# A change to a kernel

A Trainium2 kernel in raw Bass. Each change is traced through the code before it is run; then its result is given, and at the end why.

## The inputs

From the reference program:

~~~python
kernel_name = 'mk_lm_tower_d1_tok_ids1024_r4_27d7bc'
~~~

The reference program's inputs, by name, type and shape:

~~~text
x: int32 [16, 512]
L0_tok_emb_0: float32 [5000, 256]
L0_tok_proj_0: float32 [256, 256]
L0_tok_emb_1: float32 [5000, 64]
L0_tok_proj_1: float32 [256, 64]
L0_tok_emb_2: float32 [15000, 16]
L0_tok_proj_2: float32 [256, 16]
L0_tok_emb_3: float32 [7000, 4]
L0_tok_proj_3: float32 [256, 4]
L0_attn_ln1_w: float32 [256]
L0_attn_ln1_b: float32 [256]
L0_attn_Wqk: float32 [64, 256]
L0_attn_bqk: float32 [64]
L0_attn_Wv: float32 [512, 256]
L0_attn_bv: float32 [512]
L0_attn_Wg: float32 [512, 256]
L0_attn_bg: float32 [512]
L0_attn_Wo: float32 [256, 512]
L0_attn_bo: float32 [256]
L0_attn_ln2_w: float32 [256]
L0_attn_ln2_b: float32 [256]
L0_attn_gamma: float32 [4, 64]
L0_attn_beta: float32 [4, 64]
L0_attn_pos_emb: float32 [65]
L0_ffn_w_router: float32 [256]
L0_ffn_W1: float32 [256, 1024]
L0_ffn_b1: float32 [1024]
L0_ffn_W2: float32 [1024, 256]
L0_ffn_b2: float32 [256]
~~~

## The kernel

This version passes the check below. Parts that the changes do not touch are left out, as marked.

~~~python
from contextlib import ExitStack
import numpy as np
import concourse.bass as bass
from concourse import mybir
ALU = mybir.AluOpType
ACT = mybir.ActivationFunctionType
AX = mybir.AxisListType
F32 = mybir.dt.float32
F32R = mybir.dt.float32r
I32 = mybir.dt.int32
P = 128
BATCHES, SEQ = 16, 512
TILES = SEQ // P
# ... lines 14 to 17 left out
D, DC = 256, 2
QK, GROUP, MAX_REL = 64, 64, 32
H, HC = 512, 4
# ... lines 21 to 30 stand in the diff
    ctx = ExitStack()
    with ctx:
        def sb(name, shape, dt=F32):
            return ctx.enter_context(nc.sbuf_tensor(name, shape, dt))
        def sem(name):
            return ctx.enter_context(nc.semaphore(name))
# ... lines 37 to 44 left out
        w_2 = pair("w_2", [P, FC, D])
# ... lines 46 to 50 left out
        early = sb("early", [P, n - sum(w for _, w in LATE)])
        late = sb("late", [P, sum(w for _, w in LATE)])
        def const(name):
# ... lines 54 to 60 stand in the diff
        rel_row = sb("rel_row", [1, 2 * GROUP])
        pos_row = sb("pos_row", [1, MAX_REL + 1])
        bv_rows, bo_rows, b2_rows = (sb(name, [P, 512], F32R) for name in ("bv_rows", "bo_rows", "b2_rows"))
        ones = sb("ones", [P, P], F32R)
        all_rows = sb("all_rows", [P, 3, D])
        ln2w_all, ln2b_all, router_all = (all_rows[:, i, :] for i in range(3))
# ... lines 67 to 75 left out
        zT = pair("zT", [P, DC, SEQ])
# ... lines 77 to 82 left out
        gate = sb("gate", [P, HC, SEQ])
        qk_act = gate[:, 0:2, :]
        x2 = gate[:, 2:4, :].rearrange("p a (b d) -> p (a b) d", d=D)
        scaled = sb("scaled", [P, 2, SEQ])
        heads = sb("heads", [P, 2, SEQ])
# ... lines 88 to 91 left out
        lq = [sb(name, [P, SEQ], F32R) for name in ("lq_hi_hi", "lq_hi_lo")]
        v_or_gated = pair("v_or_gated", [P, HC, SEQ])
# ... lines 94 to 97 left out
        sel = sb("sel", [P, SLOT_TILES, REC])
        junk = sb("junk", [P, SEQ])
# ... lines 100 to 106 stand in the diff
        ys = pair("ys", [P, DC, TOP])
        act = sb("act", [P, 2, 2 * TOP])
        hid = pair("hid", [P, FC // 2, 2 * TOP])
        final = sb("final", [P, SLOT_TILES, D])
        ps = ctx.enter_context(nc.psum_tensor("ps", [P, 8, 512], F32))
        rel_dram = nc.dram_tensor("rel_scratch", [GROUP, 2 * GROUP], F32, kind="Internal").ap()
        by_rank = nc.dram_tensor("by_rank", [SEQ, REC], F32, kind="Internal").ap()
# ... lines 114 to 118 left out
        for name, per in dict(
# ... lines 120 to 122 left out
            z=4, zT_ps=4, zT_hi=2, zT_lo=2,
            qk_ps=1, qk=3, scaled=4, rope=6, lq_hi=3, lq_lo=1,
            v_ps=4, v=4, v_hi=4, v_lo=4, gate_ps=4, gate=4,
# ... lines 126 to 132 stand in the diff
            PER[name] = per
            sems[name] = sem("s_" + name)
        gathered = [sem(f"s_gathered{t}") for t in range(TILES)]
        s_stored = sem("s_stored")
        s_scattered = sem("s_scattered")
        s_sel = sem("s_sel")
        s_final_put = sem("s_final_put")
        s_token_rows = sem("s_token_rows")
        s_const = sem("s_const")
# ... lines 142 to 147 stand in the diff
        s_cast = sem("s_cast")
        s_pool_set = sem("s_pool_set")
        s_set = sem("s_set")
        s_stage = {k: sem("s_stage_" + k) for k in ("proj", "qk", "v", "g", "o", "w1", "w2")}
        s_raw_used = sem("s_raw_used")
        s_scaled = sem("s_wscaled")
        s_bias = sem("s_bias")
        s_whi = sem("s_whi")
        s_wlo = sem("s_wlo")
        def after(eng, name, b, k=None):
            per = PER[name]
            k = per - 1 if k is None else k
            if isinstance(b, int) and b < 0:
                return
            eng.wait_ge(sems[name], b * per + (k + 1))
# ... lines 163 to 182 left out
        def done(ins, name):
            ins.then_inc(sems[name], 1)
# ... lines 185 to 204 left out
        def tok(t):
            return slice(P * t, P * t + P)
        def half(t):
            return slice(D * (t % 2), D * (t % 2) + D)
# ... lines 209 to 212 left out
        raw_o = sel[:, :, :].rearrange("p k n -> p (k n)")[:, 0:HC * D].rearrange("p (c n) -> p c n", c=HC)
        rec_flat = rec[:, :, :].rearrange("p t n -> p (t n)")
# ... lines 215 to 220 stand in the diff
        N_CONST = 16 * 5
        block = ctx.enter_context(nc.Block())
        @block.sync
        def _(sp):
            sp.dma_start(ids[:, 0:BATCHES * TILES], a["ids"]).then_inc(s_ids, 16)
# ... lines 226 to 231 stand in the diff
                sp.dma_start(dst, a[src]).then_inc(s_const, 16)
            sp.dma_start(raw_v, a["w_v"]).then_inc(s_stage["v"], 16)
            sp.dma_start(raw_g, a["w_g"]).then_inc(s_stage["g"], 16)
            sp.dma_start(all_rows[:, :, :].rearrange("p a n -> p (a n)"), a["rows"].partition_broadcast(P)).then_inc(s_const, 16)
            sp.dma_start(late[:, :], a["late"]).then_inc(s_const, 16)
            sp.dma_start(raw_o, a["w_o"]).then_inc(s_stage["o"], 16)
            for c in range(DC):
                sp.dma_start(raw_1[c], a["w_w1"][:, c:c + 1, :]).then_inc(s_stage["w1"], 16)
            sp.wait_ge(s_rel_row, 3)
            sp.dma_start(rel_dram, rel_row[0:1, :].unsqueeze(1).to_broadcast([1, GROUP, 2 * GROUP])).then_inc(s_rel_dram, 16)
            sp.wait_ge(s_rel_dram, 16)
            for g in range(2):
                rows_back = bass.AP(rel_dram.tensor, GROUP - 1, [[2 * GROUP - 1, GROUP], [1, GROUP]])
                sp.dma_start(rel_bias[GROUP * g:GROUP * g + GROUP, :], rows_back).then_inc(s_rel, 16)
            sp.wait_ge(s_wlo, SPLIT["w1"])
            for i in range(2):
                sp.dma_start(raw_2[i], a["w_w2"][:, bass.ts(i, FC // 2), :]).then_inc(s_stage["w2"], 16)
            def store_base(b):
                after(sp, "base", b)
                sp.dma_start(out[bass.ds(b * SEQ, SEQ), :].rearrange("(t p) d -> p t d", p=P), base).then_inc(s_stored, 16)
            def load_selected(b):
# ... lines 253 to 255 left out
                apart(sp, *waits)
                sp.dma_start(sel[:, :, :], by_rank[0:TOP, :].rearrange("(k p) n -> p k n", p=P)).then_inc(s_sel, 16)
            store_base(0)
            load_selected(0)
            with sp.Fori(1, BATCHES) as b:
                store_base(b)
                load_selected(b)
            sp.wait_ge(s_stored, 16 * BATCHES)
            sp.wait_ge(s_final_put, 16 * SLOT_TILES * BATCHES)
        @block.gpsimd
        def _(pool):
# ... lines 267 to 310 left out
            def scatter(b):
                after(pool, "base", b)
                after(pool, "slot", b)
                after(pool, "weight", b)
                done(pool.tensor_copy(rec[:, :, TOKEN].bitcast(I32), token_rows[:, bass.ds(b * TILES, TILES)]), "token")
                after_apart(pool, ("token", b, 0))
                for t in range(TILES):
                    pool.indirect_dma_start(
                        by_rank, bass.IndirectOffsetOnAxis(ap=slot[:, t:t + 1].bitcast(mybir.dt.uint32), axis=0),
                        rec[:, t, :], None,
                    ).then_inc(s_scattered, 16)
            def put_final(b):
                apart(pool, (s_stored, (b + 1) * 16), (s_sel, (b + 1) * 16), (sems["final"], (b + 1) * SLOT_TILES))
                for k in range(SLOT_TILES):
                    pool.indirect_dma_start(
                        out, bass.IndirectOffsetOnAxis(ap=sel[:, k, TOKEN:TOKEN + 1].bitcast(mybir.dt.uint32), axis=0),
                        final[:, k, :], None,
                    ).then_inc(s_final_put, 16)
# ... lines 329 to 333 left out
            def step(b, first=False, second=False, last=False):
# ... lines 335 to 343 left out
                if not first and not second:
                    put_final(b - 2)
# ... lines 346 to 350 left out
                if last:
# ... lines 352 to 354 left out
            step(0, first=True)
            step(1, second=True)
# ... lines 357 to 365 stand in the diff
        def _(sc):
            def split_hi(k, w, raw):
# ... lines 368 to 378 left out
            def switch_table(function):
                sc.activation(table_probe[:, 1:2], table_probe[:, 0:1], function)
            def take_h(b, p):
# ... lines 382 to 384 left out
                done(sc.activation(h[:, 2 * p:2 * p + 2, :], ps[:, 1, :].rearrange("p (t n) -> p t n", t=2),
                                   ACT.Copy, scale=float(D ** 0.5)), "h")
            def make_z(b, p):
                after(sc, "shift0", b)
                for t in (2 * p, 2 * p + 1):
                    item(sc, "zT_ps", b, t - 2)
                    done(sc.activation(z[:, t % 2, :], h[:, t, :], ACT.Identity, bias=shift[0][:, t:t + 1],
                                       scale=rstd[0][:, t:t + 1]), "z")
            def make_y(b, p):
# ... lines 394 to 396 left out
                for t in (2 * p, 2 * p + 1):
                    done(sc.activation(y[:, t, :], x2[:, t, :], ACT.Identity, bias=shift[2][:, t:t + 1],
                                       scale=rstd[2][:, t:t + 1]), "y")
            def zT_hi(b, p):
                after(sc, "zT_ps", b, 2 * p + 1)
                after(sc, "gate_ps", b - 1)
                done(sc.activation(
                    zT[0][:, :, D * p:D * p + D].rearrange("p c (t x) -> p t c x", x=P),
                    ps[:, p, :].rearrange("p (t c x) -> p t c x", t=2, c=DC), ACT.Copy), "zT_hi")
            def take_qk(b):
                after(sc, "qk_ps", b)
                after(sc, "gated_lo", b - 1)
                done(sc.activation(qk_act[:, 0, :], ps[:, 0, :], ACT.Silu, bias=b_qk), "qk")
                for here, there in ((slice(0, QK), slice(QK, P)), (slice(QK, P), slice(0, QK))):
                    done(sc.activation(qk_act[here, 1, :], ps[there, 0, :], ACT.Silu, bias=b_qk[there, :]), "qk")
            def scale_heads(b, p):
                for j in range(2):
# ... lines 414 to 418 left out
                    done(sc.activation(scaled[:, j, :], qk_act[:, j, :], ACT.Identity,
                                       bias=head_bias[:, 2 * p + j:2 * p + j + 1],
                                       scale=head_gain[:, 2 * p + j:2 * p + j + 1]), "scaled")
            def take_v(b, ts):
                for t in ts:
                    after(sc, "v_ps", b, t)
                    after(sc, "out_ps", b - 1)
                    done(sc.activation(v[:, t, :], ps[:, 2 + t % 2, :], ACT.Silu), "v")
            def take_gate(b, e):
                after(sc, "gate_ps", b, e)
                if e < 2:
                    after(sc, "scaled", b)
                else:
                    after(sc, "base", b - 1)
                done(sc.activation(gate[:, e, :], ps[:, e % 2, :], ACT.Silu, bias=b_g[:, e:e + 1]), "gate")
            def take_ys(b):
                after(sc, "ys_ps", b)
                done(sc.activation(ys[0][:, :, :], ps[:, 7, :].rearrange("p (c n) -> p c n", c=DC), ACT.Copy), "ys_hi")
            def gelu(b, g):
                after(sc, "ff1_ps", b, g)
                item(sc, "hid_lo", b, g - 2)
                for f in (2 * g, 2 * g + 1):
                    done(sc.activation(act[:, g % 2, TOP * (f % 2):TOP * (f % 2) + TOP], ps[:, 5 + 2 * (g % 2), half(f)],
                                       ACT.Gelu_apprx_tanh, bias=b_1[:, f:f + 1]), "act")
            def hid_hi(b, g):
                after(sc, "act", b, 2 * g + 1)
                after(sc, "ff2_ps", b - 1, g)
                done(sc.activation(hid[0][:, g, :], act[:, g % 2, :], ACT.Copy), "hid_hi")
# ... lines 447 to 451 left out
            def v_hi(b, ts):
                for t in ts:
                    after(sc, "v", b, t)
                    after(sc, "wo_ps", b - 1)
                    done(sc.activation(v_split[0][:, t, :], v[:, t, :], ACT.Copy), "v_hi")
# ... lines 457 to 460 left out
            def lq_hi(b):
                after(sc, "rope", b, 2)
                after(sc, "out_ps", b - 1)
                for o in (lq[0][0:QK, :], lq[0][QK:P, :], lq[1][0:QK, :]):
                    done(sc.activation(o, heads[0:QK, 0, :], ACT.Copy), "lq_hi")
# ... lines 466 to 468 left out
                done(sc.activation(kv[0][:, :], ps[:, 3, :], ACT.Copy), "kv_hi")
                done(sc.activation(kv[1][QK:P, :], ps[0:QK, 3, :], ACT.Copy), "kv_hi")
# ... lines 471 to 477 stand in the diff
            rows_hi(0, 1)
            take_h(0, 0)
# ... lines 480 to 483 left out
            switch_table(ACT.Silu)
            make_z(0, 0)
            make_z(0, 1)
            zT_hi(0, 0)
            zT_hi(0, 1)
# ... lines 489 to 492 left out
            def step(b, first=False, second=False, last=False):
                more = not last
# ... lines 495 to 497 left out
                v_hi(b, (0, 1))
# ... lines 499 to 502 left out
                if first:
                    split_hi("o", w_o, raw_o)
                    sc.wait_ge(s_stage["w1"], 16 * DC)
# ... lines 506 to 513 stand in the diff
                take_gate(b, 2)
                take_lk(b)
# ... lines 516 to 522 stand in the diff
                if more:
                    rows_hi(b + 1, 1)
                gated_hi(b, 0)
                if more:
                    rows_hi(b + 1, 2)
                    take_h(b + 1, 0)
                gated_hi(b, 1)
# ... lines 530 to 540 stand in the diff
                        sc.activation(w_2[0][:, bass.ts(i, FC // 2), :], raw_2[i], ACT.Copy).then_inc(s_whi, 1)
# ... lines 542 to 565 stand in the diff
                step(b)
            step(BATCHES - 1, last=True)
# ... lines 568 to 570 left out
            take_ys(BATCHES - 1)
            for g in range(FC // 2):
                gelu(BATCHES - 1, g)
                hid_hi(BATCHES - 1, g)
        @block.vector
        def _(ve):
            ve.memset(ids[:, BATCHES * TILES:], VOCAB).then_inc(s_set, 1)
            ve.wait_ge(s_ids, 16)
            ve.tensor_scalar(ids[:, 0:BATCHES * TILES], ids[:, 0:BATCHES * TILES].bitcast(mybir.dt.uint32),
                             float(VOCAB), None, ALU.min).then_inc(s_cast, 1)
# ... lines 581 to 587 stand in the diff
            def split_half_lo(k, i, w, raw):
                ve.wait_ge(s_whi, SPLIT[k] - 1 + i)
                ve.tensor_tensor(w[1], raw, f32(w[0]), ALU.subtract).then_inc(s_wlo, 1)
            def split_row(rows_, raw, before_):
                ve.tensor_copy(rows_[0:1, :], raw).then_inc(s_bias, 1)
                ve.wait_ge(s_bias, before_ + 1)
                ve.tensor_tensor(rows_[32:33, :], raw, f32(rows_[0:1, :]), ALU.subtract).then_inc(s_bias, 1)
            def scale_weight(k, raw):
                ve.wait_ge(s_raw_used, 1 + ("qk", "g", "v").index(k))
                for c in range(DC):
                    ve.tensor_scalar(raw[:, c, :], raw[:, c, :], ln1_w[:, c:c + 1], None, ALU.mult).then_inc(s_scaled, 1)
# ... lines 599 to 604 left out
            def root_arg(i, b, scale, add):
                after(ve, f"mv{i}", b)
                after(ve, f"rstd{i}", b - 1)
                if i != 1:
                    after(ve, f"shift{i}", b - 1)
                    ve.tensor_scalar(neg_mean[i][:, :], mv[i][:, :, 0], -1.0, None, ALU.mult)
                done(ve.tensor_scalar(arg[i][:, :], mv[i][:, :, 1], scale, add, ALU.mult, ALU.add), f"arg{i}")
            def rows_lo(b, t):
                after(ve, "rows_hi", b, t)
                done(ve.tensor_tensor(rowsT[1][:, t % 2, :], ps[:, 0, 0:EC * P], f32(rowsT[0][:, t % 2, :]),
                                      ALU.subtract), "rows_lo")
# ... lines 616 to 620 left out
            def zT_lo(b, p):
                after(ve, "zT_hi", b, p)
                o = zT[1][:, :, D * p:D * p + D].rearrange("p c (t x) -> p t c x", x=P)
                hi = f32(zT[0][:, :, D * p:D * p + D]).rearrange("p c (t x) -> p t c x", x=P)
                done(ve.tensor_tensor(o, ps[:, p, :].rearrange("p (t c x) -> p t c x", t=2, c=DC), hi,
                                      ALU.subtract), "zT_lo")
            def rope(b, p):
                after(ve, "scaled", b, 2 * p)
                after(ve, "quad_ps", b - 1)
                after(ve, "lkT_ps", b - 1)
                done(ve.tensor_tensor(heads[:, p, :], scaled[:, 0, :], cos, ALU.mult), "rope")
                after(ve, "scaled", b, 2 * p + 1)
# ... lines 633 to 635 left out
            def split_lq(b):
                after(ve, "lq_hi", b)
                done(ve.tensor_tensor(lq[1][QK:P, :], heads[0:QK, 0, :], f32(lq[0][0:QK, :]), ALU.subtract), "lq_lo")
            def take_ys(b):
                after(ve, "ys_hi", b)
                done(ve.tensor_tensor(ys[1][:, :, :], ps[:, 7, :].rearrange("p (c n) -> p c n", c=DC), f32(ys[0][:, :, :]),
                                      ALU.subtract), "ys_lo")
            def split_hidden(b, g):
                after(ve, "hid_hi", b, g)
                done(ve.tensor_tensor(hid[1][:, g, :], act[:, g % 2, :], f32(hid[0][:, g, :]), ALU.subtract), "hid_lo")
            def result(b):
                after(ve, "ff2_ps", b)
                sel_loaded(ve, b)
                final_put(ve, b - 1)
                for k in range(SLOT_TILES):
                    done(ve.scalar_tensor_tensor(final[:, k, :], ps[:, 6, half(k)], sel[:, k, WEIGHT:WEIGHT + 1],
                                                 sel[:, k, D:2 * D], ALU.mult, ALU.add), "final")
            def take_lk(b):
                after(ve, "lk_hi", b)
                done(ve.tensor_tensor(lk[:, :, 1, :], ps[:, 3, 0:TILES * QK].rearrange("p (t c) -> p t c", c=QK),
                                      f32(lk[:, :, 0, :]), ALU.subtract), "lk_lo")
            def take_quad(b):
                after(ve, "quad_ps", b)
                blocks = [slice(GROUP * g, GROUP * g + GROUP) for g in range(2)]
                for g, r in enumerate(blocks):
                    done(ve.scalar_tensor_tensor(
                        pre[r, :, :], ps[r, 2, :].rearrange("p (t x) -> p t x", x=P)[:, :, r], 1.0 / GROUP,
                        rel_bias[r, :].unsqueeze(1).to_broadcast([GROUP, TILES, GROUP]), ALU.mult, ALU.add), "pre")
                after(ve, "out_ps", b - 1)
                for g, r in enumerate(blocks):
                    after(ve, "pre", b, g)
                    done(ve.scalar_tensor_tensor(attnT[r, :, r], pre[r, :, :], 0.0, pre[r, :, :],
                                                 ALU.max, ALU.mult), "attn")
            def split_kv(b):
                after(ve, "kv_hi", b)
                done(ve.tensor_tensor(kv[1][0:QK, :], ps[0:QK, 3, :], f32(kv[0][0:QK, :]), ALU.subtract), "kv_lo")
            def take_out(b, e):
                after(ve, "out_ps", b, e)
                after(ve, "gate", b, e)
                done(ve.tensor_tensor(gate[:, e, :], ps[:, 2 if e % 2 == 0 else 4, :], gate[:, e, :], ALU.mult), "prod")
                after(ve, "gated_hi", b, e)
                done(ve.tensor_tensor(gated[1][:, e, :], gate[:, e, :], f32(gated[0][:, e, :]), ALU.subtract), "gated_lo")
            def wo_stats(b, p):
                after(ve, "wo_ps", b, p)
                normal_stats(1, b, p, lambda t: ps[:, 3 + p, half(t)])
                if p == 1:
                    root_arg(1, b, 1.0, EPS)
            def tail2(b, p, between=None):
                after(ve, "rstd1", b)
                after(ve, "h_plus", b)
                for t in (2 * p, 2 * p + 1):
                    done(ve.scalar_tensor_tensor(x2[:, t, :], ps[:, 3 + p, half(t)], mv[1][:, t, 0:1], ln2w_all,
                                                 ALU.subtract, ALU.mult), "t2")
                for t in (2 * p, 2 * p + 1):
                    after(ve, "t2", b, t)
                    done(ve.scalar_tensor_tensor(x2[:, t, :], x2[:, t, :], rstd[1][:, t:t + 1], h_plus[:, t, :],
                                                 ALU.mult, ALU.add), "h2")
                if between:
                    between()
                after(ve, "h2", b, 2 * p + 1)
                normal_stats(2, b, p, lambda t: x2[:, t, :])
                if p == 1:
                    root_arg(2, b, 1.0, EPS)
            def scores(b, p):
                after(ve, "tanh", b - 1)
# ... lines 701 to 726 stand in the diff
            def make_weight(b):
                after(ve, "tanh", b)
# ... lines 729 to 736 stand in the diff
            h_stats(0, 0)
            scale_weight("qk", raw_qk)
            ve.tensor_tensor(b_qk, b_qk, ps[:, 3, 0:1], ALU.add).then_inc(s_bias, 1)
# ... lines 740 to 754 left out
            zT_lo(0, 0)
            zT_lo(0, 1)
            ve.tensor_tensor(b_g, b_g, ps[:, 4, 0:HC], ALU.add).then_inc(s_bias, 1)
# ... lines 758 to 764 stand in the diff
            ve.wait_ge(s_pool_set, 4)
            ve.wait_ge(s_rel, 16 * 2)
            def step(b, first=False, second=False, last=False):
                more = not last
                rope(b, 0)
                if first:
# ... lines 771 to 778 stand in the diff
                rope(b, 1)
# ... lines 780 to 796 stand in the diff
                take_out(b, 0)
                if more:
                    rows_lo(b + 1, 2)
                take_out(b, 1)
                if more:
# ... lines 802 to 827 stand in the diff
                tail2(b, 1)
            step(0, first=True)
            step(1, second=True)
# ... lines 831 to 841 stand in the diff
                split_hidden(BATCHES - 1, g)
            result(BATCHES - 1)
        @block.tensor
        def _(pe):
            def bias_products(k):
                pe.wait_ge(s_stage[k], 16)
                if k == "qk":
                    for c in range(DC):
                        m = pe.matmul(ps[:, 3, 0:1], raw_qk[:, c, :], ln1_b[:, c:c + 1], start=(c == 0), stop=(c == 1))
                if k == "g":
                    for e in range(HC):
                        for c in range(DC):
                            m = pe.matmul(ps[:, 4, e:e + 1], raw_g[:, c, tok(e)], ln1_b[:, c:c + 1],
                                          start=(c == 0), stop=(c == 1))
                if k == "v":
                    for c in range(DC):
                        m = pe.matmul(ps[0:1, 5, :], ln1_b[:, c:c + 1], raw_v[:, c, :], start=(c == 0), stop=(c == 1))
                m.then_inc(s_raw_used, 1)
            def rows_T(b, t):
# ... lines 861 to 865 left out
                for c in range(EC):
                    m = pe.transpose(ps[:, 0, tok(c)], rows[:, t, tok(c)], ident)
                done(m, "rowsT_ps")
            def embed_mm(b, t):
                after(pe, "rows_lo", b, t)
                if t == 0:
                    after(pe, "gate", b - 1)
                if t == 2:
                    after(pe, "h", b, 0)
                for c in range(EC):
                    m = mm3(pe, ps[:, 1, half(t)], both(rowsT, lambda x: x[:, t % 2, tok(c)]),
                            both(w_proj, lambda x: x[:, c, :]), c == 0, c == EC - 1)
                if t % 2:
                    done(m, "h_ps")
            def z_T(b, p):
                after(pe, "rows_lo", b)
                after(pe, "h", b)
                for t in (2 * p, 2 * p + 1):
                    after(pe, "z", b, t)
                    for c in range(DC):
                        m = pe.transpose(ps[:, t // 2, D * (t % 2) + P * c:D * (t % 2) + P * c + P],
                                         z[:, t % 2, tok(c)], ident)
                    done(m, "zT_ps")
# ... lines 889 to 914 left out
            def selected_T(b):
                sel_loaded(pe, b)
                after(pe, "act", b - 1)
                for c in range(DC):
                    for k in range(SLOT_TILES):
                        m = pe.transpose(ps[:, 7, TOP * c + P * k:TOP * c + P * k + P], sel[:, k, tok(c)], ident)
                done(m, "ys_ps")
            def ff1(b, g):
                if g == 0:
                    after(pe, "ys_hi", b)
                    after(pe, "ys_lo", b)
                if g >= 2:
                    after(pe, "act", b, 2 * g - 3)
                for f in (2 * g, 2 * g + 1):
                    for c in range(DC):
                        m = mm3(pe, ps[:, 5 + 2 * (g % 2), half(f)], both(w_1, lambda x: x[:, c, tok(f)]),
                                both(ys, lambda x: x[:, c, :]), c == 0, c == 1)
                done(m, "ff1_ps")
            def ff2(b, gs):
                for g in gs:
                    after(pe, "hid_lo", b, g)
                    if g == 0:
                        after(pe, "final", b - 1)
                        pe.matmul(ps[:, 6, :], ones[:, :], b2_rows[:, :], start=True, stop=False, skip_group_check=True)
                    for f in (2 * g, 2 * g + 1):
                        for k in range(SLOT_TILES):
                            slots = slice(TOP * (f % 2) + P * k, TOP * (f % 2) + P * k + P)
                            for i, j in ((0, 0), (1, 0), (0, 1)):
                                m = pe.matmul(ps[:, 6, half(k)], hid[i][:, g, slots], w_2[j][:, f, :],
                                              start=False, stop=(f == FC - 1 and j == 1),
                                              skip_group_check=True)
                    done(m, "ff2_ps")
            def quad(b):
                after(pe, "rope", b)
                after(pe, "v", b)
                for t in range(TILES):
                    m = pe.matmul(ps[:, 2, tok(t)], heads[QK:P, 1, tok(t)], heads[QK:P, 0, tok(t)],
                                  start=True, stop=True)
                done(m, "quad_ps")
                for t in range(TILES):
                    m = pe.transpose(ps[:, 3, QK * t:QK * t + QK], heads[0:QK, 1, tok(t)], ident[0:QK, 0:QK])
                done(m, "lkT_ps")
# ... lines 957 to 965 left out
            def outs(b, e):
                bank = 2 if e % 2 == 0 else 4
                if e == 1:
                    after(pe, "rank", b - 1)
                if e == 0:
                    after(pe, "kv_lo", b)
                    after(pe, "lq_lo", b)
                    after(pe, "attn", b)
                if e >= 2:
                    after(pe, "prod", b, e - 2)
                for i in range(2):
                    pe.matmul(ps[:, bank, :], kv[i][:, tok(e)], lq[i][:, :], start=(i == 0), stop=False,
                              skip_group_check=True)
                for t in range(TILES):
                    m = pe.matmul(ps[:, bank, tok(t)], v[:, t, tok(e)], attnT[:, t, :],
                                  start=False, stop=True, skip_group_check=True)
                done(m, "out_ps")
            def project(b, p):
                after(pe, "gated_lo", b)
                pe.matmul(ps[:, 3 + p, :], ones[:, :], bo_rows[:, :], start=True, stop=False, skip_group_check=True)
                for t in (2 * p, 2 * p + 1):
                    for e in range(HC):
                        m = mm3(pe, ps[:, 3 + t // 2, half(t)], both(gated, lambda x: x[:, e, tok(t)]),
                                both(w_o, lambda x: x[:, e, :]), False, e == HC - 1, shared=True)
                    if t % 2:
                        done(m, "wo_ps")
            def score_row(b):
                after(pe, "score", b)
                after(pe, "t2", b)
                for t in range(TILES):
                    m = pe.transpose(ps[:, 4, tok(t)], score[:, t:t + 1].to_broadcast([P, P]), ident)
                done(m, "srow_ps")
# ... lines 998 to 1000 left out
            pe.wait_ge(s_wlo, SPLIT["proj"])
            embed_mm(0, 0)
            rows_T(0, 1)
            bias_products("qk")
            embed_mm(0, 1)
            rows_T(0, 2)
            bias_products("g")
            embed_mm(0, 2)
            rows_T(0, 3)
            embed_mm(0, 3)
            bias_products("v")
            z_T(0, 0)
            z_T(0, 1)
            pe.wait_ge(s_wlo, SPLIT["qk"])
            def step(b, first=False, second=False, last=False):
                more = not last
# ... lines 1017 to 1029 stand in the diff
                if not first and not second:
                    ff2(b - 2, (2, 3))
                gates(b, 0)
# ... lines 1033 to 1040 stand in the diff
                kvs(b)
                if more:
                    embed_mm(b + 1, 0)
                    rows_T(b + 1, 1)
                outs(b, 0)
                if more:
                    embed_mm(b + 1, 1)
                    rows_T(b + 1, 2)
                outs(b, 1)
                if more:
# ... lines 1051 to 1060 stand in the diff
                    ff1(b - 1, 1)
                if first:
                    pe.wait_ge(s_wlo, SPLIT["o"])
                    pe.wait_ge(s_bias, 9)
# ... lines 1065 to 1083 stand in the diff
                ff1(BATCHES - 1, g)
            ff2(BATCHES - 1, range(FC // 2))
def constants():
    half = QK // 2
    inv = (np.float32(10000.0) ** (-np.arange(half, dtype=np.float32) / np.float32(half))).astype(np.float32)
    ang = (np.arange(SEQ, dtype=np.float32)[:, None] * inv[None, :]).astype(np.float32)
    sin, cos = np.sin(ang).T, np.cos(ang).T
    return {
        "cos": np.concatenate([cos] * 4).astype(np.float32),
        "sin": np.concatenate([-sin, sin, sin, -sin]).astype(np.float32),
        "ident": np.eye(P, dtype=np.float32),
        "before": (np.arange(P)[None, :] < np.arange(P)[:, None]).astype(np.float32),
    }
def kernel(**inputs):
# ... lines 1098 to 1115 left out
    def by_head(x):
        q, lq, k, lk = x
        cols = []
        for lin, quad in ((lq, q), (lk, k)):
            cols += [np.concatenate([lin, swap(quad)]), np.concatenate([swap(lin), quad])]
        return np.ascontiguousarray(np.stack(cols, 1))
    bqk = g["L0_attn_bqk"]
    columns = {
        "ln1_w": column(g["L0_attn_ln1_w"], DC),
        "ln1_b": column(g["L0_attn_ln1_b"], DC),
        "b_qk": column(np.concatenate([bqk, swap(bqk)]), 1),
        "b_g": column(g["L0_attn_bg"], HC),
        "b_1": column(g["L0_ffn_b1"], FC),
        "head_gain": by_head(g["L0_attn_gamma"]),
        "head_bias": by_head(g["L0_attn_beta"]),
        **constants(),
    }
    def side_by_side(names):
        return np.ascontiguousarray(np.concatenate([columns[name] for name, _ in names], 1))
    arrays = {
        "ids": np.ascontiguousarray(g["x"].reshape(-1, P).T),
        "token_rows": np.ascontiguousarray(np.arange(BATCHES * SEQ, dtype=np.int32).reshape(-1, P).T),
# ... lines 1138 to 1142 left out
        "w_o": rows_of(g["L0_attn_Wo"].T, HC),
        "w_w1": rows_of(g["L0_ffn_W1"], DC),
# ... lines 1145 to 1150 stand in the diff
        "rows": np.concatenate([g["L0_attn_ln2_w"], g["L0_attn_ln2_b"], g["L0_ffn_w_router"].reshape(-1)]),
        "pos": g["L0_attn_pos_emb"][:MAX_REL + 1].reshape(1, -1),
# ... lines 1153 to 1156 left out
    out = nc.dram_tensor("out_0", (BATCHES * SEQ, D), F32, kind="ExternalOutput").ap()
    build(nc, aps, out)
    r = run_bass_kernel_spmd(nc, [{"in_" + k: x for k, x in arrays.items()}], core_ids=[0])
    return r.results[0]["out_0"].reshape(BATCHES, SEQ, D)
~~~

## The check

Each version is built for the chip and then run in the instruction-level simulator with its race detector on. The run must end, and the outputs must be finite and agree with the reference within bounds. A version can fail by a data race, a semaphore race, a deadlock, NaN or inf, wrong values, a read of memory that it has not written, or a refusal by the build. The simulator fills memory that was never written with NaN and refuses most reads of bytes that still belong to an earlier tile. The race detector takes semaphore waits and drains, with what follows from them, as order. Queue order serves between TensorE's matmuls and transposes, except in the row-tile case below; on another engine it does not order a compute instruction's write after an earlier compute instruction's read, whatever the distance. It also counts as data races, when nothing orders them, two engines on one PSUM bank and 32-partition quadrant, reads included; two matmuls from different row tiles of one tiling mode into one bank and quadrant; and two Pool instructions in which different Q7 cores both read or both write the same 16 partitions, the cores being counted from each operand's start partition. A wait on an engine's compute instruction covers its earlier compute instructions. Most reads of SBUF or PSUM bytes last written under another tensor's name are refused, padding included.

## Change 1, to the kernel above

~~~diff
--- before.py
+++ after.py
@@ -21,10 +21,12 @@
 F, FC = 1024, 8
 TOP = 256
 EPS = 1e-5
+TINY = 2.0 ** -126
+SCORE_SCALE = 2.0 ** 24
 SLOT_TILES = TOP // P
 WEIGHT, TOKEN = 2 * D, 2 * D + 1
 REC = 2 * D + 2
-LATE = [("before", P), ("cos", SEQ), ("sin", SEQ)]
+LATE = [("cos", SEQ), ("sin", SEQ)]
 COLUMNS = [("ident", P), ("head_gain", 4), ("head_bias", 4), ("ln1_w", DC), ("ln1_b", DC),
            ("b_qk", 1), ("b_g", HC), ("b_1", FC)] + LATE
 def build(nc, a, out):
@@ -54,7 +56,7 @@
             c = cols[name]
             k = early.shape[1]
             return early[:, c] if c.stop <= k else late[:, c.start - k:c.stop - k]
-        ident, head_gain, head_bias, ln1_w, ln1_b, b_qk, b_g, b_1, before, cos, sin = (
+        ident, head_gain, head_bias, ln1_w, ln1_b, b_qk, b_g, b_1, cos, sin = (
             const(name) for name, _ in COLUMNS)
         rel_bias = sb("rel_bias", [P, GROUP])
         table_probe = sb("table_probe", [1, 2])
@@ -100,7 +102,7 @@
         junk8 = junk[:, :].bitcast(mybir.dt.uint8)
         pre = junk[:, 0:TILES * GROUP].rearrange("p (t x) -> p t x", x=GROUP)
         score = sb("score", [P, TILES])
-        counts = sb("counts", [P, TILES, 3])
+        ties = sb("ties", [P, 2 * SEQ - P], mybir.dt.bfloat16)
         rank = sb("rank", [P, TILES])
         slot = sb("slot", [P, TILES], I32)
         half_tanh = sb("half_tanh", [P, TILES])
@@ -126,7 +128,7 @@
             lkT_ps=1, lk_hi=1, lk_lo=1, quad_ps=1, pre=2, attn=2,
             kv_ps=4, kv_hi=2, kv_lo=1, out_ps=4, prod=4, gated_hi=4, gated_lo=4,
             wo_ps=2, t2=4, h2=4, y=4, score=4, base=4,
-            srow_ps=1, count=11, rank=1, slot=1, tanh=1, weight=1, token=1,
+            srow_ps=1, rank=4, slot=1, tanh=1, weight=1, token=1,
             ys_ps=1, ys_hi=1, ys_lo=1,
             ff1_ps=4, act=8, hid_hi=4, hid_lo=4, ff2_ps=4, final=2, ids=1,
         ).items():
@@ -142,6 +144,7 @@
         s_pos = sem("s_pos")
         s_ids = sem("s_loaded_ids")
         s_early = sem("s_early")
+        s_before = sem("s_before")
         s_rel_row = sem("s_rel_row")
         s_rel_dram = sem("s_rel_dram")
         s_rel = sem("s_rel")
@@ -215,6 +218,7 @@
         rec_half = [rec_flat[:, REC * 2 * i:REC * 2 * i + F] for i in range(2)]
         raw_1 = [x.rearrange("p (c n) -> p c n", c=1) for x in rec_half]
         raw_2 = [x.rearrange("p (c n) -> p c n", c=FC // 2) for x in rec_half]
+        before = scaled[:, 0, 0:P]
         bv_raw = junk[0:1, :]
         bo_raw, b2_raw = (h_plus[0:1, i:i + 2, :].rearrange("p a n -> p (a n)") for i in (0, 2))
         SPLIT = dict(proj=1, qk=2, v=3, g=4, o=5, w1=7, w2=9)
@@ -226,6 +230,7 @@
             sp.dma_start(raw_proj, a["w_proj"]).then_inc(s_stage["proj"], 16)
             sp.dma_start(early[:, :], a["early"]).then_inc(s_early, 16)
             sp.dma_start(token_rows[:, :], a["token_rows"]).then_inc(s_token_rows, 16)
+            sp.dma_start(before, a["before"]).then_inc(s_before, 16)
             sp.dma_start(pos_row[:, :], a["pos"]).then_inc(s_pos, 16)
             sp.dma_start(raw_qk, a["w_qk"]).then_inc(s_stage["qk"], 16)
             for dst, src in ((bv_raw, "b_v"), (bo_raw, "b_o"), (b2_raw, "b_2")):
@@ -357,9 +362,9 @@
             with pool.Fori(2, BATCHES - 1) as b:
                 step(b)
             step(BATCHES - 1, last=True)
-            put_final(BATCHES - 2)
             root(2, BATCHES - 1)
             add_base(BATCHES - 1)
+            put_final(BATCHES - 2)
             scatter(BATCHES - 1)
             put_final(BATCHES - 1)
         @block.scalar
@@ -471,7 +476,7 @@
             def router_tanh(b):
                 after(sc, "score", b)
                 after(sc, "weight", b - 1)
-                done(sc.activation(half_tanh[:, :], score[:, :], ACT.Tanh, scale=0.5), "tanh")
+                done(sc.activation(half_tanh[:, :], score[:, :], ACT.Tanh, scale=0.5 / SCORE_SCALE), "tanh")
             sc.wait_ge(s_pool_set, 4)
             split_hi("proj", w_proj, raw_proj)
             rows_hi(0, 0)
@@ -506,8 +511,9 @@
                     for c in range(DC):
                         sc.activation(w_1[0][:, c:c + 1, :], raw_1[c], ACT.Copy).then_inc(s_whi, 1)
                 take_v(b, (2, 3))
+                v_hi(b, (2, 3))
+                lq_hi(b)
                 take_gate(b, 0)
-                v_hi(b, (2, 3))
                 take_gate(b, 1)
                 if not first:
                     router_tanh(b - 1)
@@ -516,7 +522,6 @@
                 take_gate(b, 3)
                 if more:
                     rows_hi(b + 1, 0)
-                lq_hi(b)
                 take_kv(b)
                 if not first:
                     switch_table(ACT.Gelu_apprx_tanh)
@@ -530,11 +535,17 @@
                 if more:
                     rows_hi(b + 1, 3)
                 gated_hi(b, 2)
-                if not first:
-                    take_ys(b - 1)
-                if more:
+                if more:
+                    if not first:
+                        take_ys(b - 1)
                     take_h(b + 1, 1)
                 gated_hi(b, 3)
+                if last:
+                    take_ys(b - 1)
+                    for g in range(FC // 2):
+                        gelu(b - 1, g)
+                        hid_hi(b - 1, g)
+                    return
                 if first:
                     sc.wait_ge(s_stage["w2"], 16 * 2)
                     for i in range(2):
@@ -542,24 +553,20 @@
                 if not first:
                     gelu(b - 1, 0)
                     hid_hi(b - 1, 0)
-                if more:
-                    make_z(b + 1, 0)
+                make_z(b + 1, 0)
                 if not first:
                     gelu(b - 1, 1)
                     hid_hi(b - 1, 1)
-                if more:
-                    zT_hi(b + 1, 0)
-                    make_z(b + 1, 1)
+                zT_hi(b + 1, 0)
+                make_z(b + 1, 1)
                 if not first:
                     gelu(b - 1, 2)
                     hid_hi(b - 1, 2)
-                if more:
-                    zT_hi(b + 1, 1)
-                if not first:
                     gelu(b - 1, 3)
+                zT_hi(b + 1, 1)
+                switch_table(ACT.Silu)
+                if not first:
                     hid_hi(b - 1, 3)
-                if more:
-                    switch_table(ACT.Silu)
             step(0, first=True)
             step(1, second=True)
             with sc.Fori(2, BATCHES - 1) as b:
@@ -581,7 +588,8 @@
             for rows_ in (bv_rows, bo_rows, b2_rows):
                 ve.memset(f32(rows_[:, :]), 0.0).then_inc(s_set, 1)
             ve.memset(f32(ones[:, :]), 1.0).then_inc(s_set, 1)
-            ve.memset(counts[:, :, :], 0.0).then_inc(s_set, 1)
+            ve.memset(ties[:, 0:SEQ - P], -TINY).then_inc(s_set, 1)
+            ve.memset(ties[:, SEQ:], 0.0).then_inc(s_set, 1)
             def split_lo(k, w, raw):
                 ve.wait_ge(s_whi, SPLIT[k])
                 ve.tensor_tensor(w[1][:, :, :], raw, f32(w[0][:, :, :]), ALU.subtract).then_inc(s_wlo, 1)
@@ -701,26 +709,17 @@
                 for t in (2 * p, 2 * p + 1):
                     after(ve, "y", b, t)
                     item(ve, "score", b, t - 2)
-                    done(ve.tensor_tensor_reduce(junk[:, half(t)], y[:, t, :], router_all, 1.0, 0.0,
-                                                 ALU.mult, ALU.add, score[:, t:t + 1]), "score")
+                    done(ve.scalar_tensor_tensor(junk[:, half(t)], y[:, t, :], SCORE_SCALE, router_all, ALU.mult, ALU.mult,
+                                                 accum_out=score[:, t:t + 1]), "score")
             def count_higher(b, ts):
                 after(ve, "srow_ps", b)
+                after(ve, "slot", b - 1)
                 for t in ts:
-                    s = score[:, t:t + 1]
-                    from_t = ps[:, 4, P * t:SEQ]
-                    room = [junk8[:, SEQ * i:SEQ * i + SEQ] for i in (t % 2, 2 + t % 2)]
-                    if t >= 2:
-                        after(ve, "count", b, (1, 4)[t - 2])
-                    done(ve.tensor_scalar(room[0][:, P * t:SEQ], from_t, s, 0.0, ALU.is_gt, ALU.add,
-                                          accum_out=counts[:, t, 0:1]), "count")
-                    if t:
-                        done(ve.tensor_scalar(room[0][:, 0:P * t], ps[:, 4, 0:P * t], s, 0.0, ALU.is_ge, ALU.add,
-                                              accum_out=counts[:, t, 1:2]), "count")
-                    done(ve.scalar_tensor_tensor(room[1][:, 0:P], ps[:, 4, tok(t)], s, before, ALU.is_equal,
-                                                 ALU.mult, accum_out=counts[:, t, 2:3]), "count")
-            def make_rank(b):
-                after(ve, "count", b)
-                done(ve.tensor_reduce(rank[:, :], counts[:, :, :], AX.X, ALU.add), "rank")
+                    room = junk8[:, SEQ * t:SEQ * t + SEQ]
+                    earlier = ties[:, SEQ - P - P * t:2 * SEQ - P - P * t]
+                    done(ve.scalar_tensor_tensor(room, ps[:, 4, :], score[:, t:t + 1], earlier, ALU.subtract, ALU.is_gt,
+                                                 accum_out=rank[:, t:t + 1]), "rank")
+            def make_slot(b):
                 after(ve, "rank", b)
                 scattered(ve, b - 1)
                 done(ve.tensor_copy(slot[:, :], rank[:, :]), "slot")
@@ -729,8 +728,10 @@
                 scattered(ve, b - 1)
                 done(ve.tensor_scalar(rec[:, :, WEIGHT], half_tanh[:, :], 0.5, 0.5, ALU.mult, ALU.add), "weight")
             ve.wait_ge(s_early, 16)
+            ve.wait_ge(s_before, 16)
             ve.tensor_scalar(head_gain[0:QK, 2:4], head_gain[0:QK, 2:4], 1.0 / SEQ, None, ALU.mult).then_inc(s_set, 1)
             ve.tensor_scalar(head_bias[0:QK, 2:4], head_bias[0:QK, 2:4], 1.0 / SEQ, None, ALU.mult).then_inc(s_set, 1)
+            ve.tensor_scalar(ties[:, SEQ - P:SEQ], before, -TINY, None, ALU.mult).then_inc(s_set, 1)
             split_lo("proj", w_proj, raw_proj)
             rows_lo(0, 0)
             rows_lo(0, 1)
@@ -758,7 +759,7 @@
             ve.wait_ge(s_const, N_CONST)
             ve.tensor_tensor(bv_raw, bv_raw, ps[0:1, 5, :], ALU.add).then_inc(s_bias, 1)
             ve.wait_ge(s_bias, 3)
-            ve.wait_ge(s_set, 8)
+            ve.wait_ge(s_set, 10)
             split_row(bv_rows, bv_raw, 3)
             split_lo("v", w_v, raw_v)
             split_lo("g", w_g, raw_g)
@@ -771,8 +772,6 @@
                     split_row(bo_rows, bo_raw, 5)
                     split_row(b2_rows, b2_raw, 7)
                     split_lo("o", w_o, raw_o)
-                if not first and not second:
-                    result(b - 2)
                 if not first:
                     scores(b - 1, 0)
                     scores(b - 1, 1)
@@ -780,17 +779,19 @@
                 if first:
                     for c in range(DC):
                         split_half_lo("w1", c, both(w_1, lambda x: x[:, c:c + 1, :]), raw_1[c])
-                if not first:
-                    count_higher(b - 1, (0, 1, 2))
+                split_lq(b)
+                if not first and not second:
+                    result(b - 2)
+                if not first:
+                    count_higher(b - 1, (0, 1))
                 take_lk(b)
                 if not first:
-                    count_higher(b - 1, (3,))
-                    make_rank(b - 1)
+                    count_higher(b - 1, (2, 3))
+                    make_slot(b - 1)
                     make_weight(b - 1)
                 if more:
                     rows_lo(b + 1, 0)
                 take_quad(b)
-                split_lq(b)
                 split_kv(b)
                 if more:
                     rows_lo(b + 1, 1)
@@ -802,26 +803,34 @@
                     h_stats(b + 1, 0)
                     rows_lo(b + 1, 3)
                 take_out(b, 2)
-                if not first:
-                    take_ys(b - 1)
-                if more:
+                if more:
+                    if not first:
+                        take_ys(b - 1)
                     h_stats(b + 1, 1)
                 take_out(b, 3)
                 if first:
                     for i in range(2):
                         split_half_lo("w2", i, both(w_2, lambda x: x[:, bass.ts(i, FC // 2), :]), raw_2[i])
+                if last:
+                    wo_stats(b, 0)
+                    take_ys(b - 1)
+                    wo_stats(b, 1)
+                    tail2(b, 0)
+                    split_hidden(b - 1, 0)
+                    tail2(b, 1)
+                    for g in (1, 2, 3):
+                        split_hidden(b - 1, g)
+                    return
                 if not first:
                     split_hidden(b - 1, 0)
                 wo_stats(b, 0)
                 if not first:
                     split_hidden(b - 1, 1)
-                if more:
-                    zT_lo(b + 1, 0)
+                zT_lo(b + 1, 0)
                 wo_stats(b, 1)
                 if not first:
                     split_hidden(b - 1, 2)
-                if more:
-                    zT_lo(b + 1, 1)
+                zT_lo(b + 1, 1)
                 tail2(b, 0)
                 if not first:
                     split_hidden(b - 1, 3)
@@ -831,11 +840,11 @@
             with ve.Fori(2, BATCHES - 1) as b:
                 step(b)
             step(BATCHES - 1, last=True)
-            result(BATCHES - 2)
             scores(BATCHES - 1, 0)
             scores(BATCHES - 1, 1)
+            result(BATCHES - 2)
             count_higher(BATCHES - 1, range(TILES))
-            make_rank(BATCHES - 1)
+            make_slot(BATCHES - 1)
             make_weight(BATCHES - 1)
             take_ys(BATCHES - 1)
             for g in range(FC // 2):
@@ -1017,13 +1026,11 @@
                 qk(b)
                 if first:
                     pe.wait_ge(s_bias, 5)
-                    pe.wait_ge(s_set, 8)
+                    pe.wait_ge(s_set, 10)
                     pe.wait_ge(s_wlo, SPLIT["v"])
                 vs(b, (0, 1))
-                if second:
-                    pe.wait_ge(s_wlo, SPLIT["w2"])
                 if not first and not second:
-                    ff2(b - 2, (0, 1))
+                    ff2(b - 2, (1,))
                 if first:
                     pe.wait_ge(s_wlo, SPLIT["g"])
                 vs(b, (2, 3))
@@ -1033,8 +1040,8 @@
                 gates(b, 1)
                 if not first:
                     score_row(b - 1)
+                quad(b)
                 gates(b, 2)
-                quad(b)
                 gates(b, 3)
                 if more:
                     rows_T(b + 1, 0)
@@ -1051,10 +1058,18 @@
                     embed_mm(b + 1, 2)
                     rows_T(b + 1, 3)
                 outs(b, 2)
-                if not first:
+                if last:
+                    outs(b, 3)
+                    project(b, 0)
+                    project(b, 1)
                     selected_T(b - 1)
-                if more:
-                    embed_mm(b + 1, 3)
+                    for g in range(FC // 2):
+                        ff1(b - 1, g)
+                    ff2(b - 1, range(FC // 2))
+                    return
+                if not first:
+                    selected_T(b - 1)
+                embed_mm(b + 1, 3)
                 outs(b, 3)
                 if not first:
                     ff1(b - 1, 0)
@@ -1065,19 +1080,20 @@
                 project(b, 0)
                 if not first:
                     ff1(b - 1, 2)
-                if more:
-                    z_T(b + 1, 0)
+                z_T(b + 1, 0)
                 project(b, 1)
                 if not first:
                     ff1(b - 1, 3)
-                if more:
-                    z_T(b + 1, 1)
+                z_T(b + 1, 1)
+                if second:
+                    pe.wait_ge(s_wlo, SPLIT["w2"])
+                if not first:
+                    ff2(b - 1, (0,))
             step(0, first=True)
             step(1, second=True)
             with pe.Fori(2, BATCHES - 1) as b:
                 step(b)
             step(BATCHES - 1, last=True)
-            ff2(BATCHES - 2, range(FC // 2))
             score_row(BATCHES - 1)
             selected_T(BATCHES - 1)
             for g in range(FC // 2):
@@ -1145,6 +1161,7 @@
         "w_w2": rows_of(g["L0_ffn_W2"], FC),
         "early": side_by_side(COLUMNS[:-len(LATE)]),
         "late": side_by_side(LATE),
+        "before": columns["before"],
         "b_v": g["L0_attn_bv"].reshape(1, H),
         "b_o": np.tile(g["L0_attn_bo"], 2).reshape(1, 2 * D),
         "b_2": np.tile(g["L0_ffn_b2"], 2).reshape(1, 2 * D),
~~~

### Trace

1. Hunks in order.
- Constants: TINY and SCORE_SCALE added; `before` leaves LATE and becomes a view `scaled[:, 0, 0:P]` with its own DMA and `s_before`.
- `counts` becomes `ties` [128, 896] bf16; `count=11, rank=1` becomes `rank=4`.
- Pool tail: `put_final(14)` moves behind `root(2, 15)` and `add_base(15)`.
- Scalar: tanh scale; `v_hi(2,3)` and `lq_hi` ahead of `take_gate(b, 0)`; separate last-step ending; `gelu(b-1, 3)` ahead of `zT_hi(b+1, 1)`, and `hid_hi(b-1, 3)` after `switch_table(ACT.Silu)`.
- Vector: ties setup, scores through `scalar_tensor_tensor`, one count instruction per tile, `split_lq` earlier, `result(b-2)` after the scores, last-step ending, tail order.
- TensorE: `s_set` wait 8 to 10; `ff2(.,0)` at the end of the previous step (bank 6); `quad` (banks 2, 3) before `gates(b, 2)`; last-step ending.
- Host: array `before`.

2. Ties geometry. The slice is `ties[:, 384-128t : 896-128t]`, 512 wide. For t=0 it is 384..896: the `before` block, then zeros. For t=3 it is 0..512: 384 columns of -TINY, then the `before` block. Columns 0:384, 384:512 and 512:896 are each written once, so nothing is unwritten. The largest stop is 896, the tensor's width.

3. Does the comparison give the old rank? `(x - s) > e`. For an earlier token e = -2^-126, so equality gives 0 > -TINY, true, which matches the old `is_ge`. For a later token e = 0, strict. In the diagonal block e is -TINY where column < partition and -0 elsewhere; the token itself gives 0 > -0, false. 2^-126 is a normal bf16 value. The 2^24 scale is exact and keeps small differences well above TINY. Tanh divides it out with `0.5 / SCORE_SCALE`. Rank sums are at most 511, exact in fp32. The accumulator of `scalar_tensor_tensor` was already used as a sum in the old third count.

4. Operands. The count has one PSUM input (`ps[:, 4, :]`), one bf16 SBUF input and an SBUF pointer scalar. Only one tensor input is from PSUM, as the Trainium skill's PSUM page requires. Scores use `y` and `router_all`, both starting at partition 0.

5. `s_set` count: ids 1, three rows, ones 1, two ties memsets = 7; head_gain and head_bias 9; the ties block 10. Vector waits 10 before any count, which also closes the read after write on `ties`. TensorE waits 10 too. `N_CONST` is still b_v, b_o, b_2, rows, late = 5 DMAs.

6. `before` in `scaled`: it is written by the DMA, and Vector waits `s_before` 16 before its read. The next writer is `scale_heads(0, .)` on Scalar. Its `qk` inputs come from `qk_ps`, whose zT operands Vector produced later than the ties instruction, and a wait on a later instruction covers earlier ones. Whether a raw weight view also lies in `scaled` is in left-out lines 209-212.

7. Junk overlap. Rooms take bytes 512t..512t+511, ending at 2048, exactly `junk`. The score instructions write all of junk before; `srow_ps` follows all four scores, so `after(ve, "srow_ps", b)` orders them. `pre` uses bytes 0..1023 in `take_quad`. `make_slot(b-1)` waits for all four ranks first, replacing the removed `make_rank` wait. For the next rank write over the slot copy's read, `after(ve, "slot", b - 1)` is present. `score` is rewritten only after `rank` was waited for.

8. Bank 4: `outs(b, 1)` waits `rank` of b-1 with default k = 3, i.e. 4(b-1)+4, all four reads. `score_row` still waits `t2`. Bank 4 is ordered both ways.

9. Bank 6 and ff2. Step 1 ends with `ff2(0,(0,))`; step 2 runs groups 1, then 2 and 3; step 14 ends with `ff2(13,(0,))`; step 15 finishes 13 and runs all of 14; the tail runs 15. Each group runs once, and only the bias matmul has start=True. At the end of step b, g=0 waits `final(b-2)`, given by `result(b-2)` inside step b. At step 15, `final(13)` comes from `result(13)`. The first use of w_2 is behind the moved `SPLIT["w2"]` wait.

10. Did the removed early wait on `s_wlo` order anything else? raw_2 lives in `rec`, and `make_weight(0)` writes `rec` in step 1. Vector's `tail2(0, .)` waits `rstd1`, which depends on statistics issued after the w2 splits; that covers the reads.

11. `lq_hi` early: it needs `rope(b, 2)`, the first rope on Vector in the step, and `out_ps(b-1)`. `split_lq` then waits for it; before it Scalar only needs `vs(b,(2,3))`, which needs `ff2(b-2,(1,))`, whose `hid_lo` was made in step b-1. No cycle. `outs(b, 0)` waits `lq_lo`, and Vector waits `out_ps` before the next rope overwrites `heads`.

12. `quad` early: it waits rope and v, both earlier than the take of gate 2. The wait on all `v` protects banks 2 and 3. Vector reaches `rope(b,1)` after `scores(b-1)`, and neither needs gates 2.

13. End of a middle step. Scalar `gelu(3)` needs `ff1_ps` 3 and `hid_lo` 1; TensorE `ff1(3)` needs only act item 3, and Vector makes `split_hidden(1)` early. `zT_hi(1)` then needs `z_T(b+1,1)`, issued straight after `ff1(3)`. Vector's `zT_lo(1)` follows, then `tail2(0)` and `split_hidden(3)`. It drains.

14. Last step. TensorE does both projects, then `selected_T(14)`; Vector does `wo_stats(0)`, `take_ys`, `wo_stats(1)`. Scalar's `gelu(2)` needs `hid_lo` 0, after `tail2(15,0)`, which needs Pool's rstd1 and h_plus. `gelu(3)` needs `hid_lo` 1, after `tail2(15,1)`, again with no Scalar item. This ends.

15. Does `result(b-2)` after `scores(b-1)` lock Pool? Scores need y, hence `root(2, b-1)`. In the tail, `root(2, 15)` now stands before `put_final(14)`, so y(15), scores, result(14), put_final(14) runs through. Inside `step`, `put_final(b - 2)` must likewise follow `root(2, b-1)`; the lines 335-343 and 346-350 that decide this are left out. The unchanged step beside the corrected tail is compatible with root already being first, and no printed line shows a cycle.

16. SBUF: late loses 512 bytes, counts 48, ties adds 1792, about 1.2 KiB net per partition; the total cannot be formed. Semaphores: `count` goes and `s_before` comes.

17. Weighing: no printed line gives a fault. The riskiest new accesses are the rooms over `junk` before `pre`, closed by `after(ve, "rank", b)` in `make_slot`. The remaining risks are the Pool order inside the step (a deadlock) and the unseen raw views. The forecast is a pass.

Verdict before the run: it passes the check (chance of passing: 77 in 100).

### Result

The version passed the check. It also gave the right result on a Trainium2 chip.

## Why change 1 passed

A near version deadlocked:

~~~text
DeadlockException: Deadlock detected!
simulate(): machine quiescent with 5 timeline(s) still parked — deadlock:
  Core 0: PL waits for DVE, DVE waits for ACT, ACT waits for PL.
  The program has branches, so an instruction said to be still to come may never run.
  Core 0: PL is stuck at I-488 (RegisterMove, just before kernel.py:330): s_final (Sem169) is 28 and must be >= 30. DVE I-2083 (TensorScalarPtr, kernel.py:659) would add 1, but comes 18 instructions after I-2056, where DVE is stuck; 3 more instructions would add to it.
[cut]
~~~

From that version to this one:

~~~diff
--- before.py
+++ after.py
@@ -363,7 +363,7 @@
                 step(b)
             step(BATCHES - 1, last=True)
-            put_final(BATCHES - 2)
             root(2, BATCHES - 1)
             add_base(BATCHES - 1)
+            put_final(BATCHES - 2)
             scatter(BATCHES - 1)
             put_final(BATCHES - 1)
@@ -843,8 +843,8 @@
             scores(BATCHES - 1, 0)
             scores(BATCHES - 1, 1)
+            result(BATCHES - 2)
             count_higher(BATCHES - 1, range(TILES))
             make_slot(BATCHES - 1)
             make_weight(BATCHES - 1)
-            result(BATCHES - 2)
             take_ys(BATCHES - 1)
             for g in range(FC // 2):
~~~

The easiest place to break was the tail after `step(BATCHES - 1, last=True)`. Vector now runs `scores` of batch 15 before `result(BATCHES - 2)`, and `put_final` of batch 14 waits for `(b + 1) * SLOT_TILES` = 30 on `sems["final"]`. The scores wait for `y`, which Scalar makes from `rstd[2]` and `shift[2]`, and those need Pool's `root(2, BATCHES - 1)`. The line that keeps this right is `put_final(BATCHES - 2)` placed after `root` and `add_base`: Pool supplies the root before it waits for the result.

The near version had `put_final` first. Its message shows the circle PL, DVE, ACT, PL. `s_final` is 28, which is 14 results of 2, and Pool needs 30. I-2083, which would add 1, comes 18 instructions after I-2056, where DVE is stuck; that is likely the first wait for `y` in `scores`.

Moving `result` ahead of the counts brings it nearer, but it still follows both scores, so by the code that move alone would leave the circle (not run). The deciding rule is from the code: an engine must not wait for work that needs something it issues later itself. The message confirms it.

The trace in hindsight. Step 15 decided it: it walked root, y, scores, `result`, `put_final` in the tail, the chain that the near version closed into a circle. Its doubt about Pool's order inside `step` rested on left-out lines; the pass settles it for this check, as it does the unseen raw views of steps 6 and 17 and the unformed space total of step 16.

One false statement, in step 11: "before it Scalar only needs `vs(b,(2,3))`". The moved `v_hi(b, (2, 3))` also waits `after(sc, "wo_ps", b - 1)`, work of the step before, so the conclusion stands.

Step 17 ranked the `junk` rooms as riskiest and the Pool order inside `step` only as a remaining risk; the near run shows that Pool order was the closer danger, though in the tail and not inside `step`.

To carry over. When a consumer such as `result` is moved behind work that needs another engine's later output, walk the unrolled tail as well as the loop body, and check that the engine waiting for that consumer issues its own contribution first.
